# A change to a kernel

A Trainium2 kernel in raw Bass for eight cores. Each change is traced through the code before it is run; then its result is given, and at the end why.

## The inputs

From the reference program:

~~~python
kernel_name = 'mk_seq_postln_d1_jaxref_4096_a620c1'
def setup_inputs(seed: int = 0):
    np.random.seed(seed)
    _w = jnp.asarray
    def _L0_attn_setup():
        import jax, jax.numpy as jnp
        import numpy as np
        from jax import lax
        BLOCK_LEN = 128
        NEG_INF = -1000000000.0
        key = jax.random.key(seed)
        ks = jax.random.split(key, 8)
        N, L, Dm = (2, 8192, 4096)
        W, H, dh = (1024, 16, 64)
        s = lambda fan: 1.0 / np.sqrt(fan)
        return {'inputs': jax.random.normal(ks[0], (N, L, Dm), jnp.float32), 'conv_w': jax.random.normal(ks[1], (3, Dm, 3 * W), jnp.float32) * s(3 * Dm), 'conv_b': jnp.zeros((3 * W,), jnp.float32), 'wq': jax.random.normal(ks[2], (W, H, dh), jnp.float32) * s(W), 'bq': jnp.zeros((H, dh), jnp.float32), 'wk': jax.random.normal(ks[3], (W, H, dh), jnp.float32) * s(W), 'bk': jnp.zeros((H, dh), jnp.float32), 'wv': jax.random.normal(ks[4], (W, H, dh), jnp.float32) * s(W), 'bv': jnp.zeros((H, dh), jnp.float32), 'wo': jax.random.normal(ks[5], (H, dh, W), jnp.float32) * s(H * dh), 'bo': jnp.zeros((W,), jnp.float32), 'proj_w': jax.random.normal(ks[6], (W, Dm), jnp.float32) * s(W), 'proj_b': jnp.zeros((Dm,), jnp.float32)}
    _L0_attn_in = _L0_attn_setup()
    def _L0_ffn_setup():
        import jax, jax.numpy as jnp
        import numpy as np
        B, L, H, Dh, M = (4, 2048, 16, 256, 1024)
        D = H * Dh
        key = jax.random.key(seed)
        kx, ku, kd, kp = jax.random.split(key, 4)
        x = jax.random.normal(kx, (B, L, D), dtype=jnp.float32)
        up = jax.random.normal(ku, (H, Dh, M), dtype=jnp.float32)
        down = jax.random.normal(kd, (H, M, Dh), dtype=jnp.float32)
        perm = jax.random.permutation(kp, D)
        return {'x': x, 'up': up, 'down': down, 'perm': perm}
    _L0_ffn_in = _L0_ffn_setup()
    _d = {
        "L0_attn_inputs": _L0_attn_in["inputs"],
        "L0_attn_conv_w": _L0_attn_in["conv_w"],
        "L0_attn_conv_b": _L0_attn_in["conv_b"],
        "L0_attn_wq": _L0_attn_in["wq"],
        "L0_attn_bq": _L0_attn_in["bq"],
        "L0_attn_wk": _L0_attn_in["wk"],
        "L0_attn_bk": _L0_attn_in["bk"],
        "L0_attn_wv": _L0_attn_in["wv"],
        "L0_attn_bv": _L0_attn_in["bv"],
        "L0_attn_wo": _L0_attn_in["wo"],
        "L0_attn_bo": _L0_attn_in["bo"],
        "L0_attn_proj_w": _L0_attn_in["proj_w"],
        "L0_attn_proj_b": _L0_attn_in["proj_b"],
        "L0_ffn_up": _L0_ffn_in["up"],
        "L0_ffn_down": _L0_ffn_in["down"],
        "L0_ffn_perm": _L0_ffn_in["perm"],
    }
    _x0 = _d["L0_attn_inputs"]
    _d["L0_attn_inputs"] = jax.random.normal(jax.random.fold_in(jax.random.key(seed), 1), (1, 8192, 4096), dtype=_x0.dtype)
    del _x0
    return _d
~~~

## The kernel

This version passes the check below.

~~~python
import numpy as np
import ml_dtypes
import concourse.bass as bass
import concourse.mybir as mybir
from contextlib import ExitStack
from concourse.bass_utils import run_bass_kernel_spmd
F32 = mybir.dt.float32
BF16 = mybir.dt.bfloat16
I32 = mybir.dt.int32
AF = mybir.ActivationFunctionType
ALU = mybir.AluOpType
AX = mybir.AxisListType
NCORE = 8
T = 1024
D = 4096
W = 1024
H = 16
CO = 3072
NB = 8
NG = 8
GROUPS = ([(c, g) for g in range(NG) for c in (0, 1)]
          + [(c, g) for c in range(2, 22) for g in range(NG)]
          + [(22, 4), (22, 5), (23, 4), (22, 6), (23, 5), (22, 7), (23, 6), (22, 1),
             (23, 7), (22, 2), (23, 1), (22, 3), (23, 2), (22, 0), (23, 3), (23, 0)])
FIRST = {c: min(i for i, cg in enumerate(GROUPS) if cg[0] == c) for c in range(24)}
LAST = {c: max(i for i, cg in enumerate(GROUPS) if cg[0] == c) for c in range(24)}
EVAC0 = {LAST[c] + (1 if c == 22 else 2): c for c in range(23)}
EVAC1 = {LAST[c] + (3 if 0 < c < 22 else 2): c for c in range(23)}
SEMS = ['cset', 'ck', 'xst0', 'xst1', 'xst2', 'xst3', 'xst4',
        'wst0', 'wst1', 'wst2', 'wld',
        'dve_v', 'dve_t', 'dve_u', 'act_u', 'pe_u', 'act_a', 'dve_ev',
        'dve_const', 'dve_khz',
        'pe_f', 'act_f',
        'pe_sc', 'dve_red', 'act_exp', 'dve_soft', 'dve_p', 'pe_tp', 'dve_pt',
        'pe_o', 'act_o',
        'xs0', 'xs1', 'xs2', 'yst0', 'yst1', 'yst2',
        'pe_pj', 'dve_s1', 'act_sq', 'pe_st',
        'act_fq', 'pe_fm', 'pe_fe', 'dve_f', 'act_sd',
        'dve_n', 'dve_yp', 'pe_up', 'act_g', 'pe_dn', 'dve_s2', 'act_c', 'pe_s2',
        'dve_lo', 'dve_lt']
SEMS += [f'wl{n}' for n in range(9)] + [f'pwg{n}' for n in range(9)] + [f'yl{n}' for n in range(8)]
SEMS += [f'sct{n}' for n in range(8)]
TASKS = [(h, 0) for h in range(H)] + [(h, 1) for h in range(H - 1, -1, -1)]
NT = len(TASKS)
NR = 24
NW = 9
WSLOT = (5, 4, 0, 1, 2, 3, 6, 7, 8)
RELOAD = H - NW
def wslot(t):
    h, hf = TASKS[t]
    if hf and h < RELOAD:
        owner = H - 1 - (RELOAD - 1 - h)
        return WSLOT[owner % NW], (3 if owner >= NW else 2)
    return WSLOT[h % NW], (2 if h >= NW else 1)
def bf(t, o32, *shape):
    n = int(np.prod(shape))
    ap = t[:, o32:o32 + n // 2].bitcast(BF16)
    return fold(ap, shape)
def f32(t, o32, *shape):
    n = int(np.prod(shape))
    return fold(t[:, o32:o32 + n], shape)
def fold(ap, shape):
    if len(shape) == 1:
        return ap
    names = [f"d{i}" for i in range(len(shape))]
    return ap.rearrange("p (" + " ".join(names) + ") -> p " + " ".join(names),
                        **{n: s for n, s in zip(names, shape)})
class Mem:
    def __init__(self, nc, ent):
        self.nc = nc
        self.dram(nc)
        sb = lambda n, s, d: ent(nc.sbuf_tensor(n, s, d))
        self.c_ident = sb("c_ident", [128, 128], BF16)
        self.c_mask = sb("c_mask", [128, 128], BF16)
        self.c_perm = sb("c_perm", [128, 32], I32)
        self.c_convb = sb("c_convb", [128, 24], F32)
        self.c_bq = sb("c_bq", [128, 8], F32)
        self.c_bqs = sb("c_bqs", [128, 8], F32)
        self.c_bk = sb("c_bk", [128, 8], F32)
        self.c_bv = sb("c_bv", [128, 8], F32)
        self.c_bo = sb("c_bo", [128, 8], F32)
        self.c_ones = sb("c_ones", [128, 64], BF16)
        self.c_onesf = sb("c_onesf", [128, 128], F32)
        self.c_eps = sb("c_eps", [128, 1], F32)
        AR = sb("AR", [128, 52256], F32)
        AR1 = AR[:, 0:16384]
        AR2 = AR[:, 16384:32768]
        AR3 = AR[:, 32768:45056]
        SC = AR[:, 45056:49152]
        SC2 = AR[:, 49152:50720]
        self.PS = ent(nc.psum_tensor("PS", [128, 8, 512], F32))
        self.V = bf(AR, 0, 32, 4, 512)
        self.xstage5 = f32(AR, 32768, 5, 2, 2, 513)
        self.wstage = f32(AR, 45056, 3, 3, 512)
        self.U = bf(AR, 49664, 2, 4, 4, 128)
        self.Uf = bf(AR, 49664, 2, 4, 512)
        self.Uneg = bf(AR, 43264, 2, 4, 128)
        self.Unegf = bf(AR, 43264, 2, 512)
        self.tsum = f32(AR, 51712, 512)
        self.half = sb("half", [128, 512], F32)[:, :]
        self.qh = bf(AR1, 0, 8, 1024)
        self.khLz = f32(AR1, 4096, 4096)
        self.khHz = f32(AR1, 8192, 4096)
        self.khL = bf(AR1, 4096, 8, 1024)
        self.khH = bf(AR1, 8192, 8, 1024)
        self.vh = bf(AR1, 12288, 8, 1024)
        self.R = f32(AR, 0, NR, 2, 512)
        self.Wring = bf(AR, 24576, NW, 4096)
        self.Wup = bf(AR, 24576, NW, 2, 2, 1024)[:, :, 0, :, :]
        self.Wdn = bf(AR, 24576, NW, 2, 8, 256)[:, :, 1, :, :]
        self.yp = bf(AR, 45056, 4, 2, 512)
        self.hid = bf(AR, 43008, 2, 2, 8, 512)[:, :, 0, :, :]
        self.mean = f32(AR, 49168, 2, 512)
        self.rstd = f32(AR, 50192, 2, 512)
        self.sstat = bf(AR, 51216, 2, 2, 512)
        self.xstage = f32(AR, 40960, 3, 2, 513)
        self.s1 = [f32(AR, o, 2, 512) for o in (32768, 33792, 47104)]
        self.s1bf = bf(AR, 48144, 2, 2, 512)
        self.sqbf = bf(AR, 51216, 2, 2, 512)
        self.wq = bf(AR2, 0, 8, 1024)
        self.wk = bf(AR2, 4096, 8, 1024)
        self.wv = bf(AR2, 8192, 8, 1024)
        self.pwq = bf(AR2, 0, 4, 8, 1024)
        self.qkv = bf(AR3, 0, 24, 1024)
        self.o = bf(AR3, 0, 8, 1024)
        self.ao = bf(AR3, 4096, 8, 1024)
        self.wo = bf(AR, 45056, 8, 1024)
        self.pwstage = ([bf(AR, 50720 + 512 * n, 1024) for n in range(3)]
                        + [bf(AR, 40960 + 512 * n, 1024) for n in range(6)])
        self.p = [bf(SC2, 0, 8, 128), bf(self.half, 0, 8, 128)]
        self.pT4 = bf(SC2, 512, 2, 8, 128)
        self.pT2 = bf(SC2, 512, 2, 1024)
        self.nmx = f32(SC2, 1536, 8)
        self.ssum8 = f32(SC2, 1544, 8)
        self.rec8 = f32(SC2, 1552, 8)
        self.flat = self.PS[:, :, :].rearrange("p b n -> p (b n)")
        self.ptbank = self.PS[:, 4, :].bitcast(BF16)
    def dram(self, nc):
        def ein(n, s, d):
            return nc.dram_tensor(n, s, d, kind="ExternalInput")
        self.xeo = ein("xeo", [16, 128, 2, 2, 513], F32)
        self.xT = [ein(f"xT{n}", [D, 513], F32) for n in range(2)]
        self.conv_w = ein("conv_w", [24, NG, 128, 3, 512], F32)
        self.conv_b = ein("conv_b", [128, 24], F32)
        self.d_wq = ein("wq", [W, W], F32)
        self.d_wk = ein("wk", [W, W], F32)
        self.d_wv = ein("wv", [W, W], F32)
        self.d_bq = ein("bq", [128, 8], F32)
        self.d_bk = ein("bk", [128, 8], F32)
        self.d_bv = ein("bv", [128, 8], F32)
        self.d_wo = ein("wo", [W, W], F32)
        self.d_bo = ein("bo", [128, 8], F32)
        self.d_pw = ein("proj_w", [D, W], F32)
        self.d_ffn = ein("ffn", [H, 128, 4096], F32)
        self.d_perm = ein("perm", [128, 32], I32)
        self.d_mask = ein("mask", [128, 128], BF16)
        self.d_ident = ein("ident", [128, 128], BF16)
        self.out = [nc.dram_tensor(f"out{n}", [D, 512], F32, kind="ExternalOutput")
                    for n in range(2)]
        self.y = nc.dram_tensor("y", [8, 128, 2, 512], F32, kind="Internal")
    def bank(self, b):
        return self.PS[:, b, :]
    def pw(self, n):
        return self.pwq[:, n // 8, :, (n % 8) * 128:(n % 8 + 1) * 128]
    def sum1(self, p):
        if p < 16:
            return self.R[:, p, :, :]
        if p < 24:
            return self.s1[(p - 16) % 3]
        return self.R[:, 47 - p, :, :]
    def fbank(self, f):
        return (6 if f >= 24 else 0) + f % 2
    def obank(self):
        return self.PS[:, 5, :].rearrange("p (j n) -> p j n", j=4)
    def scores(self, pr):
        return self.flat[:, pr * 1024:(pr + 1) * 1024]
def qkv(half):
    return ([('q', m, half) for m in range(8)] + [('k', m, half) for m in range(8)]
            + [('v', 4 * half + b, mh) for b in range(4) for mh in range(2)])
PWORD = tuple(range(24, 32)) + tuple(range(24))
def pwbuf(n):
    return (n % 3, n // 3 + 1) if n < 16 else (3 + (n - 16) % 6, (n - 16) // 6 + 1)
def between():
    q1 = qkv(1)
    turn = [('p', n, 0) for n in range(32)]
    seq, ends = qkv(0), []
    for it in range(16):
        if it < 7:
            n = 4 if it < 3 else 3
            seq += q1[:3] + turn[:1] + q1[3:n] + turn[1:2]
            q1 = q1[n:]
        elif it == 7:
            seq += turn[:2]
        else:
            seq += turn[:2] + [('w', it - 8, 0)]
        turn = turn[2:]
        ends.append(len(seq))
    return tuple(seq + [('w', m, 1) for m in range(8)]), tuple(ends)
FILL, FEND = between()
NF = len(FILL)
FTURN = tuple(f for f, e in enumerate(FILL) if e[0] == 'p')
def tensor_prog(t, M, S):
    for i, (c, g) in enumerate(GROUPS):
        t.wait_ge(S['act_u'], i + 1)
        t.wait_ge(S['dve_u'], i + 1)
        if c < 2:
            t.wait_ge(S['dve_v'], 2 * g + 2)
        elif i == 0 or GROUPS[i - 1][0] != c:
            t.wait_ge(S['dve_ev'], 2 * (c - 1))
        for k in range(4):
            if c < 2:
                neg = M.Uneg[:, i % 2, k, :]
                parts = [(0, M.U[:, i % 2, 0, k, :]), (1, M.U[:, i % 2, 2, k, :]),
                         (1, M.U[:, i % 2, 3, k, :]), (2, M.U[:, i % 2, 2, k, :]),
                         (2, neg), (3, M.U[:, i % 2, 1, k, :])]
            else:
                parts = [(j, M.U[:, i % 2, u, k, :]) for j, u in enumerate((0, 2, 3, 1))]
            for n, (j, u) in enumerate(parts):
                again = n > 0 and parts[n - 1][0] == j
                more = n + 1 < len(parts) and parts[n + 1][0] == j
                first = i == FIRST[c] and k == 0
                mm = t.matmul(M.bank((c % 2) * 4 + j), u, M.V[:, g * 4 + k, j, :],
                              start=first and not again,
                              stop=(i == LAST[c] and k == 3 and not more))
        mm.then_inc(S['pe_u'], 1)
    def fill(f):
        kind, a, b = FILL[f]
        bank = M.fbank(f)
        if f >= 2:
            t.wait_ge(S['act_f'], f - 1)
        if f == 24:
            t.wait_ge(S['dve_ev'], 48)
        if kind in 'qkv':
            t.wait_ge(S['wld'], {'q': 16, 'k': 32, 'v': 48}[kind])
            t.wait_ge(S['dve_ev'], 48 if kind == 'v' else 46)
            for k in range(8):
                if kind == 'q':
                    l, r = M.wq[:, k, a * 128:(a + 1) * 128], M.qkv[:, k, b * 512:(b + 1) * 512]
                elif kind == 'k':
                    l, r = M.wk[:, k, a * 128:(a + 1) * 128], M.qkv[:, 8 + k, b * 512:(b + 1) * 512]
                else:
                    l, r = M.qkv[:, 16 + k, a * 128:(a + 1) * 128], M.wv[:, k, b * 512:(b + 1) * 512]
                mm = t.matmul(M.bank(bank), l, r, start=(k == 0), stop=(k == 7))
        elif kind == 'p':
            buf, use = pwbuf(a)
            t.wait_ge(S[f'pwg{buf}'], 16 * use)
            turned = M.bank(bank).bitcast(BF16)
            for k in range(8):
                mm = t.transpose(turned[:, k * 128:(k + 1) * 128],
                                 M.pwstage[buf][:, k * 128:(k + 1) * 128], M.c_ident[:, :])
        else:
            t.wait_ge(S['wld'], 64)
            t.wait_ge(S['act_o'], 16 if b else 8)
            for c in range(8):
                mm = t.matmul(M.bank(bank), M.wo[:, c, a * 128:(a + 1) * 128],
                              M.o[:, c, b * 512:(b + 1) * 512], start=(c == 0), stop=(c == 7))
        mm.then_inc(S['pe_f'], 1)
    def scores(it):
        b, hg, pr = it // 2, it % 2, it % 2
        sc8 = M.scores(pr).rearrange("p (j n) -> p j n", j=8)
        if it == 0:
            t.wait_ge(S['act_f'], 24)
            t.wait_ge(S['dve_khz'], 2)
        if it == 8:
            t.wait_ge(S['act_f'], FEND[6])
        if it >= 2:
            t.wait_ge(S['act_exp'], it - 1)
        for hl in range(8):
            h = hg * 8 + hl
            kh = M.khH if h % 2 else M.khL
            t.matmul(sc8[:, hl, :], M.qh[:, h // 2, b * 128:(b + 1) * 128],
                     kh[:, h // 2, b * 128:(b + 1) * 128],
                     start=(hl % 4 == 0), stop=False)
        for hl in range(8):
            mm = t.matmul(sc8[:, hl, :], M.c_ident[:, :], M.c_mask[:, :],
                          start=False, stop=(hl % 4 == 3))
        mm.then_inc(S['pe_sc'], 1)
    for f in range(24):
        fill(f)
    scores(0)
    for it in range(16):
        b, hg, pr = it // 2, it % 2, it % 2
        f0, f1 = 24 if it == 0 else FEND[it - 1], FEND[it]
        if it < 15:
            scores(it + 1)
        fill(f0)
        t.wait_ge(S['dve_p'], it + 1)
        if it >= 1:
            t.wait_ge(S['dve_pt'], it)
        for hl in range(8):
            mm = t.transpose(M.ptbank[:, hl * 128:(hl + 1) * 128],
                             M.p[pr][:, hl, :], M.c_ident[:, :])
        mm.then_inc(S['pe_tp'], 1)
        fill(f0 + 1)
        t.wait_ge(S['dve_pt'], it + 1)
        if it >= 1:
            t.wait_ge(S['act_o'], it)
        ob = M.obank()
        for hl in range(8):
            h = hg * 8 + hl
            off = (h % 2) * 64
            mm = t.matmul(ob[off:off + 64, hl // 2, :],
                          M.vh[:, b, h * 64:(h + 1) * 64], M.pT4[:, pr, hl, :],
                          start=True, stop=True,
                          tile_position=(0, 64) if h % 2 else None)
        mm.then_inc(S['pe_o'], 1)
        for f in range(f0 + 2, f1):
            fill(f)
    for f in range(FEND[15], NF):
        fill(f)
    def fin_mean(k, bank):
        t.wait_ge(S['act_fq'], k + 1)
        t.matmul(M.bank(bank), M.c_onesf[0:64, :], M.half[0:64, :],
                 start=True, stop=True).then_inc(S['pe_fm'], 1)
    def fin_sq(k, bank):
        if bank == 7:
            t.wait_ge(S['dve_f'], 4 * k + 1)
        t.matmul(M.bank(bank), M.c_onesf[64:128, :], M.half[64:128, :],
                 start=True, stop=True).then_inc(S['pe_fe'], 1)
    def colsums(s, q, first, last):
        for j in range(2):
            t.matmul(M.PS[0:64, 6, :], M.c_ones[:, :], s[:, j, :],
                     start=(first and j == 0), stop=(last and j == 1))
        for j in range(2):
            mm = t.matmul(M.PS[64:128, 6, :], M.c_ones[:, :], q[:, j, :],
                          start=(first and j == 0), stop=(last and j == 1),
                          tile_position=(0, 64))
        return mm
    def stats(p):
        t.wait_ge(S['act_sq'], p + 1)
        if p == 16:
            t.wait_ge(S['act_fq'], 1)
        colsums(M.s1bf[:, p % 2, :, :], M.sqbf[:, p % 2, :, :],
                p % 16 == 0, p % 16 == 15).then_inc(S['pe_st'], 1)
    t.wait_ge(S['act_f'], NF)
    t.wait_ge(S['cset'], 3)
    for i in range(64):
        hf, n = i // 32, i % 32
        if i >= 4:
            t.wait_ge(S['dve_s1'], i - 3)
        for k in range(8):
            mm = t.matmul(M.bank(i % 4), M.pw(n)[:, k, :],
                          M.ao[:, k, hf * 512:(hf + 1) * 512],
                          start=(k == 0), stop=(k == 7))
        mm.then_inc(S['pe_pj'], 1)
        if i % 2 and i >= 5:
            stats((i - 5) // 2)
        if i == 39:
            fin_mean(0, 4)
            fin_sq(0, 5)
    def up(n):
        slot, load = wslot(n)
        t.wait_ge(S[f'wl{slot}'], 16 * load)
        t.wait_ge(S['dve_yp'], n + 1)
        if n == 0:
            t.wait_ge(S['dve_s1'], 64)
        for mp in range(4):
            turn = 4 * n + mp
            if turn >= 2:
                t.wait_ge(S['act_g'], turn - 1)
            for m in range(2):
                col = (2 * mp + m) * 128
                for kc in range(2):
                    mm = t.matmul(M.bank(2 * (turn % 2) + m),
                                  M.Wup[:, slot, kc, col:col + 128], M.yp[:, n % 4, kc, :],
                                  start=(kc == 0), stop=(kc == 1))
            mm.then_inc(S['pe_up'], 1)
    def down(n):
        slot, _ = wslot(n)
        t.wait_ge(S['act_g'], 4 * n + 4)
        if n == 0:
            t.wait_ge(S['dve_f'], 3)
        else:
            t.wait_ge(S['dve_s2'], n)
        for dh in range(2):
            for mc in range(8):
                mm = t.matmul(M.bank(4 + dh), M.Wdn[:, slot, mc, dh * 128:(dh + 1) * 128],
                              M.hid[:, n % 2, mc, :], start=(mc == 0), stop=(mc == 7))
        mm.then_inc(S['pe_dn'], 1)
    def stats2(n):
        t.wait_ge(S['act_c'], n + 1)
        if n % 16 == 0:
            t.wait_ge(S['act_fq'], 2 + n // 16)
        colsums(M.sstat[:, 0, :, :], M.sstat[:, 1, :, :],
                n % 16 == 0, n % 16 == 15).then_inc(S['pe_s2'], 1)
    up(0)
    stats(30)
    stats(31)
    for n in range(NT):
        if n + 1 < NT:
            up(n + 1)
        if n == 17:
            fin_mean(2, 7)
        down(n)
        if n == 2:
            fin_sq(1, 7)
        if n == 0:
            fin_mean(1, 7)
        if n == 17:
            fin_sq(2, 7)
        if n >= 1:
            stats2(n - 1)
    stats2(NT - 1)
    t.wait_ge(S['act_g'], 4 * NT)
    fin_mean(3, 0)
    fin_sq(3, 1)
def vector_prog(v, M, S):
    xst = [S[f'xst{n}'] for n in range(5)]
    wst = [S[f'wst{n}'] for n in range(3)]
    def inputs(xg):
        v.wait_ge(xst[xg % 5], 16 * (xg // 5 + 1))
        e, o = M.xstage5[:, xg % 5, :, 0, :], M.xstage5[:, xg % 5, :, 1, :]
        e0, e1, o0, o1 = e[:, :, 0:512], e[:, :, 1:513], o[:, :, 0:512], o[:, :, 1:513]
        out = M.V[:, 2 * xg:2 * xg + 2, :, :]
        v.tensor_sub(out[:, :, 0, :], e0, e1)
        v.tensor_add(out[:, :, 1, :], o0, e1)
        v.tensor_sub(out[:, :, 2, :], e1, o0)
        v.tensor_sub(out[:, :, 3, :], o1, o0).then_inc(S['dve_v'], 1)
    nt = 0
    gathered = M.qkv.rearrange("p c (b r n) -> p c b r n", b=8, r=2)
    def half_out(c, sign, r, last_u):
        nonlocal nt
        ps = [M.bank((c % 2) * 4 + j) for j in range(4)]
        v.wait_ge(S['act_a'], c + 1)
        v.wait_ge(S['dve_u'], last_u)
        v.wait_ge(S['dve_ev'], 2 * c + r)
        v.scalar_tensor_tensor(M.tsum, ps[2], sign, M.half,
                               ALU.mult, ALU.add).then_inc(S['dve_t'], 1)
        nt += 1
        v.wait_ge(S['dve_t'], nt)
        v.tensor_add(gathered[:, c, :, r, :],
                     M.tsum.rearrange("p (b n) -> p b n", b=8),
                     ps[3 if r else 0].rearrange("p (b n) -> p b n", b=8)
                     ).then_inc(S['dve_ev'], 1)
    for i, (c, g) in enumerate(GROUPS):
        if i == 16:
            v.wait_ge(S['ck'], 128)
            v.tensor_scalar_mul(M.c_bqs[:, :], M.c_bq[:, :], 0.125).then_inc(S['dve_const'], 1)
        if c == 0:
            inputs(2 * g)
        if c == 1:
            inputs(2 * g + 1)
        w = M.wstage[:, i % 3, :, :]
        v.wait_ge(wst[i % 3], 16 * (i // 3 + 1))
        if i:
            v.wait_ge(S['dve_u'], i)
        n_out = sum(e < i for e in EVAC0) + sum(e < i for e in EVAC1)
        if n_out:
            v.wait_ge(S['dve_ev'], n_out)
        if c < 2:
            if i >= 2:
                v.wait_ge(S['pe_u'], i - 1)
            v.tensor_add(M.Uf[:, i % 2, 2, :], w[:, 0, :], w[:, 1, :]).then_inc(S['dve_u'], 1)
            continue
        v.tensor_add(M.tsum, w[:, 0, :], w[:, 1, :]).then_inc(S['dve_t'], 1)
        nt += 1
        if i >= 2:
            v.wait_ge(S['pe_u'], i - 1)
        v.wait_ge(S['dve_t'], nt)
        v.tensor_add(M.Uf[:, i % 2, 2, :], M.tsum, w[:, 2, :])
        v.tensor_sub(M.Uf[:, i % 2, 3, :], M.tsum, w[:, 2, :]).then_inc(S['dve_u'], 1)
        if i in EVAC0:
            half_out(EVAC0[i], 0.5, 0, i + 1)
        if i in EVAC1:
            half_out(EVAC1[i], -0.5, 1, i + 1)
    v.wait_ge(S['pe_u'], GROUPS.index((23, 1)) + 1)
    v.memset(M.khLz[64:128, :], 0).then_inc(S['dve_khz'], 1)
    v.wait_ge(S['pe_u'], GROUPS.index((23, 2)) + 1)
    v.memset(M.khHz[0:64, :], 0).then_inc(S['dve_khz'], 1)
    half_out(23, 0.5, 0, len(GROUPS))
    half_out(23, -0.5, 1, len(GROUPS))
    def row_max(it):
        v.wait_ge(S['pe_sc'], it + 1)
        v.reduce_max(M.nmx[:, it % 2:it % 2 + 1], M.scores(it % 2), axis=AX.X,
                     negate=True).then_inc(S['dve_red'], 1)
    row_max(0)
    for it in range(16):
        pr = it % 2
        v.wait_ge(S['act_exp'], it + 1)
        if it:
            v.wait_ge(S['dve_p'], it)
        v.reduce_sum(M.ssum8, M.p[pr], axis=AX.X).then_inc(S['dve_soft'], 1)
        v.wait_ge(S['dve_soft'], 2 * it + 1)
        v.reciprocal(M.rec8, M.ssum8).then_inc(S['dve_soft'], 1)
        v.wait_ge(S['dve_soft'], 2 * it + 2)
        v.tensor_mul(M.p[pr], M.p[pr],
                     M.rec8.unsqueeze(2).broadcast_to([128, 8, 128])).then_inc(S['dve_p'], 1)
        if it < 15:
            row_max(it + 1)
        v.wait_ge(S['pe_tp'], it + 1)
        if it >= 2:
            v.wait_ge(S['pe_o'], it - 1)
        v.tensor_copy(M.pT2[:, pr, :].bitcast(I32),
                      M.ptbank.bitcast(I32)).then_inc(S['dve_pt'], 1)
    two = lambda ap: ap.unsqueeze(1).broadcast_to([128, 2, 512])
    def fin(k, bank_m):
        mean, rstd = M.mean[:, k % 2, :], M.rstd[:, k % 2, :]
        v.wait_ge(S['pe_fm'], k + 1)
        v.tensor_copy(mean, M.bank(bank_m)).then_inc(S['dve_f'], 1)
        v.wait_ge(S['dve_f'], 4 * k + 1)
        v.tensor_mul(rstd, mean, mean).then_inc(S['dve_f'], 1)
    def fin_var(k, bank_e):
        rstd = M.rstd[:, k % 2, :]
        v.wait_ge(S['pe_fe'], k + 1)
        v.wait_ge(S['dve_f'], 4 * k + 2)
        v.tensor_sub(rstd, M.bank(bank_e), rstd).then_inc(S['dve_f'], 1)
    def fin_rstd(k):
        rstd = M.rstd[:, k % 2, :]
        v.wait_ge(S['act_sd'], k + 1)
        v.reciprocal(rstd, rstd).then_inc(S['dve_f'], 1)
    n_norm, normed = 0, {}
    def centre(n):
        nonlocal n_norm
        hf = n // 16
        r = M.R[:, n % NR, :, :]
        if n < NR:
            v.wait_ge(S['dve_s1'], 2 * (n if n < 16 else 47 - n) + 2)
        else:
            v.wait_ge(S[f'yl{n % 8}'], 16)
        v.wait_ge(S['dve_f'], 4 * hf + 4)
        v.tensor_sub(r, r, two(M.mean[:, hf, :])).then_inc(S['dve_n'], 1)
        v.wait_ge(S['dve_n'], n_norm + 1)
        v.tensor_mul(r, r, two(M.rstd[:, hf, :])).then_inc(S['dve_n'], 1)
        n_norm += 2
        normed[n] = n_norm
    def norm(n):
        if n not in normed:
            centre(n)
        if n >= 4:
            v.wait_ge(S['pe_up'], 4 * (n - 3))
        v.wait_ge(S['dve_n'], normed[n])
        v.tensor_copy(M.yp[:, n % 4, :, :], M.R[:, n % NR, :, :]).then_inc(S['dve_yp'], 1)
    def add(n):
        r = M.R[:, n % NR, :, :]
        v.wait_ge(S['pe_dn'], n + 1)
        v.wait_ge(S['dve_yp'], n + 1)
        v.tensor_add(r, M.PS[:, 4:6, :], r).then_inc(S['dve_s2'], 1)
    def lnout(u):
        hf = u // 16
        r = M.R[:, u % NR, :, :]
        v.wait_ge(S['act_c'], u + 1)
        v.wait_ge(S['dve_s2'], u + 1)
        v.wait_ge(S['dve_f'], 4 * (2 + hf) + 4)
        v.tensor_sub(r, r, two(M.mean[:, hf, :])).then_inc(S['dve_lt'], 1)
        v.wait_ge(S['dve_lt'], u + 1)
        v.tensor_mul(r, r, two(M.rstd[:, hf, :])).then_inc(S['dve_lo'], 1)
    for i in range(64):
        p, j = i // 2, i % 2
        v.wait_ge(S['pe_pj'], i + 1)
        v.wait_ge(S[f'xs{p % 3}'], 32 * (p // 3 + 1))
        dst = M.sum1(p)[:, j, :]
        if j == 0 and 19 <= p < 24:
            v.wait_ge(S[f'yst{(p - 16) % 3}'], 16 * ((p - 16) // 3))
            v.wait_ge(S['act_sq'], p - 2)
        v.scalar_tensor_tensor(dst, M.bank(i % 4), M.xstage[:, p % 3, j, 512:513],
                               M.xstage[:, p % 3, j, 0:512],
                               ALU.add, ALU.add).then_inc(S['dve_s1'], 1)
        if i == 42:
            fin(0, 4)
            fin_var(0, 5)
        if i == 46:
            fin_rstd(0)
        if i in (50, 54, 58):
            norm((i - 50) // 4)
    for n in range(NT):
        if n == 17:
            fin(2, 7)
            fin_var(2, 7)
        add(n)
        if n == 18:
            fin_rstd(2)
        if n + 3 < NT:
            norm(n + 3)
        if n == 1:
            fin(1, 7)
        if n == 2:
            fin_var(1, 7)
        if n == 4:
            fin_rstd(1)
        if 5 <= n < 13:
            centre(n + 11)
        if n >= 19:
            lnout(n - 19)
    lnout(13)
    lnout(14)
    fin(3, 0)
    fin_var(3, 1)
    lnout(15)
    fin_rstd(3)
    for u in range(16, NT):
        lnout(u)
def scalar_prog(s, M, S):
    wst = [S[f'wst{n}'] for n in range(3)]
    def half(c):
        s.wait_ge(S['pe_u'], LAST[c] + 1)
        if c == 0:
            s.wait_ge(S['ck'], 128)
        if c >= 1:
            s.wait_ge(S['dve_ev'], 2 * c)
        s.activation(M.half, M.bank((c % 2) * 4 + 1), AF.Identity,
                     bias=M.c_convb[:, c:c + 1], scale=0.5).then_inc(S['act_a'], 1)
    for i, (c, g) in enumerate(GROUPS):
        s.wait_ge(wst[i % 3], 16 * (i // 3 + 1))
        if i >= 2:
            s.wait_ge(S['pe_u'], i - 1)
        if c < 2:
            s.activation(M.Unegf[:, i % 2, :], M.wstage[:, i % 3, 2, :], AF.Identity, scale=-1.0)
            s.activation(M.Uf[:, i % 2, 3, :], M.wstage[:, i % 3, 2, :], AF.Identity)
        s.activation(M.Uf[:, i % 2, 0:2, :], M.wstage[:, i % 3, 0:2, :],
                     AF.Identity).then_inc(S['act_u'], 1)
        if i in EVAC0:
            half(EVAC0[i])
    half(23)
    s.wait_ge(S['dve_const'], 1)
    def fill(f):
        kind, a, b = FILL[f]
        bk, cols = M.bank(M.fbank(f)), slice(b * 512, (b + 1) * 512)
        s.wait_ge(S['pe_f'], f + 1)
        if kind == 'q':
            op = s.activation(M.qh[:, a, cols], bk, AF.Identity,
                              bias=M.c_bqs[:, a:a + 1], scale=0.125)
        elif kind == 'k':
            s.activation(M.khL[0:64, a, cols], bk[0:64, :], AF.Identity,
                         bias=M.c_bk[0:64, a:a + 1])
            op = s.activation(M.khH[64:128, a, cols], bk[64:128, :], AF.Identity,
                              bias=M.c_bk[64:128, a:a + 1])
        elif kind == 'v':
            op = s.activation(M.vh[:, a, cols], bk, AF.Identity)
        elif kind == 'p':
            op = s.activation(M.pw(PWORD[a]), bk.bitcast(BF16).rearrange("p (k n) -> p k n", k=8),
                              AF.Identity)
        else:
            op = s.activation(M.ao[:, a, cols], bk, AF.Identity, bias=M.c_bo[:, a:a + 1])
        op.then_inc(S['act_f'], 1)
    def exp(it):
        s.wait_ge(S['dve_red'], it + 1)
        if it >= 2:
            s.wait_ge(S['pe_tp'], it - 1)
        s.activation(M.p[it % 2].rearrange("p a b -> p (a b)"), M.scores(it % 2),
                     AF.Exp, bias=M.nmx[:, it % 2:it % 2 + 1]).then_inc(S['act_exp'], 1)
    for f in range(24):
        fill(f)
    exp(0)
    for it in range(16):
        b, hg = it // 2, it % 2
        f0, f1 = 24 if it == 0 else FEND[it - 1], FEND[it]
        fill(f0)
        if it < 15:
            exp(it + 1)
        fill(f0 + 1)
        s.wait_ge(S['pe_o'], it + 1)
        for j in range(hg * 4, hg * 4 + 4):
            op = s.activation(M.o[:, j, b * 128:(b + 1) * 128], M.obank()[:, j % 4, :],
                              AF.Identity, bias=M.c_bv[:, j:j + 1])
        op.then_inc(S['act_o'], 1)
        for f in range(f0 + 2, f1):
            fill(f)
    for f in range(FEND[15], NF):
        fill(f)
    def fin_copy(k):
        if k < 2:
            s.wait_ge(S['pe_st'], 16 * (k + 1))
        else:
            s.wait_ge(S['pe_s2'], 16 * (k - 1))
        if k >= 1:
            s.wait_ge(S['pe_fe'], k)
        s.activation(M.half, M.bank(6), AF.Identity,
                     scale=1.0 / (64 * D)).then_inc(S['act_fq'], 1)
    def fin_sqrt(k):
        rstd = M.rstd[:, k % 2, :]
        s.wait_ge(S['dve_f'], 4 * k + 3)
        s.activation(rstd, rstd, AF.Sqrt, bias=M.c_eps[:, :]).then_inc(S['act_sd'], 1)
    for p in range(32):
        s.wait_ge(S['dve_s1'], 2 * p + 2)
        if p >= 2:
            s.wait_ge(S['pe_st'], p - 1)
        src = M.sum1(p)
        s.activation(M.s1bf[:, p % 2, :, :], src, AF.Identity)
        s.activation(M.sqbf[:, p % 2, :, :], src,
                     AF.Square).then_inc(S['act_sq'], 1)
        if p == 16:
            fin_copy(0)
        if p == 21:
            fin_sqrt(0)
    def gelu(n):
        for mp in range(4):
            s.wait_ge(S['pe_up'], 4 * n + mp + 1)
            if n >= 2:
                s.wait_ge(S['pe_dn'], n - 1)
            s.activation(M.hid[:, n % 2, 2 * mp:2 * mp + 2, :],
                         M.PS[:, 2 * (mp % 2):2 * (mp % 2) + 2, :],
                         AF.Gelu).then_inc(S['act_g'], 1)
    gelu(0)
    fin_copy(1)
    gelu(1)
    for n in range(NT):
        if n == 16:
            fin_copy(2)
        if n + 2 < NT:
            gelu(n + 2)
        if n == 3:
            fin_sqrt(1)
        if n == 17:
            fin_sqrt(2)
        s.wait_ge(S['dve_s2'], n + 1)
        if n >= 1:
            s.wait_ge(S['pe_s2'], n)
        s.activation(M.sstat[:, 0, :, :], M.R[:, n % NR, :, :], AF.Identity)
        s.activation(M.sstat[:, 1, :, :], M.R[:, n % NR, :, :],
                     AF.Square).then_inc(S['act_c'], 1)
    fin_copy(3)
    fin_sqrt(3)
def gpsimd_prog(g, M, S):
    g.memset(M.c_ones[:, :], 1.0).then_inc(S['cset'], 1)
    g.memset(M.c_onesf[:, :], 1.0).then_inc(S['cset'], 1)
    g.memset(M.c_eps[:, :], 1e-5).then_inc(S['cset'], 1)
    for dst, src in [(M.c_ident, M.d_ident), (M.c_mask, M.d_mask),
                     (M.c_perm, M.d_perm), (M.c_convb, M.conv_b), (M.c_bq, M.d_bq),
                     (M.c_bk, M.d_bk), (M.c_bv, M.d_bv), (M.c_bo, M.d_bo)]:
        g.dma_start(dst[:, :], src[:, :]).then_inc(S['ck'], 16)
    wmat = lambda d: d.ap().rearrange("(c p) m -> p c m", p=128)
    for n, (dst, src) in enumerate([(M.wq, M.d_wq), (M.wk, M.d_wk), (M.wv, M.d_wv)]):
        g.wait_ge(S['pe_u'], GROUPS.index((23, 4 + n)) + 1)
        if n:
            g.wait_ge(S['wld'], 16 * n)
        g.dma_start(dst, wmat(src)).then_inc(S['wld'], 16)
    rows = lambda n: bass.IndirectOffsetOnAxis(ap=M.c_perm[:, n:n + 1], axis=0)
    def residual(p):
        hf = p // 16
        if p >= 3:
            g.wait_ge(S['dve_s1'], 2 * (p - 2))
        for j in range(2):
            g.indirect_dma_start(M.xstage[:, p % 3, j, :], None, M.xT[hf][:, :],
                                 rows(2 * (p % 16) + j)).then_inc(S[f'xs{p % 3}'], 16)
    def turn(n):
        buf, use = pwbuf(n)
        if n >= 22:
            g.wait_ge(S['pe_f'], FTURN[n - 6] + 1)
        elif n >= 16:
            g.wait_ge(S['pe_f'], FEND[6])
        elif n >= 3:
            g.wait_ge(S['pe_f'], FTURN[n - 3] + 1)
        g.indirect_dma_start(M.pwstage[buf], None, M.d_pw[:, :],
                             rows(PWORD[n])).then_inc(S[f'pwg{buf}'], 16)
    g.wait_ge(S['dve_ev'], 48)
    g.wait_ge(S['wld'], 48)
    g.dma_start(M.wo, wmat(M.d_wo)).then_inc(S['wld'], 16)
    for n in range(32):
        turn(n)
    g.wait_ge(S['pe_f'], FTURN[31] + 1)
    for p in range(3):
        residual(p)
    def weights(n):
        slot, _ = wslot(n)
        g.dma_start(M.Wring[:, slot, :], M.d_ffn[TASKS[n][0], :, :]).then_inc(S[f'wl{slot}'], 16)
    def scatter(u):
        h, hf = TASKS[u]
        g.wait_ge(S['dve_lo'], u + 1)
        if u >= 8:
            g.wait_ge(S[f'sct{u % 8}'], 32 * (u // 8))
        for j in range(2):
            g.indirect_dma_start(
                M.out[hf][:, :],
                bass.IndirectOffsetOnAxis(ap=M.c_perm[:, 2 * h + j:2 * h + j + 1], axis=0),
                M.R[:, u % NR, j, :], None).then_inc(S[f'sct{u % 8}'], 16)
    for p in range(3, 32):
        residual(p)
        if p == 6:
            g.wait_ge(S['pe_f'], NF)
            weights(0)
        if p == 31:
            for n in range(3):
                g.wait_ge(S[f'yst{n}'], 16 * (2 if n == 2 else 3))
            g.wait_ge(S['act_sq'], 24)
            weights(1)
    g.wait_ge(S['pe_pj'], 56)
    weights(2)
    weights(3)
    g.wait_ge(S['pe_pj'], 64)
    for n in range(4, 8):
        weights(n)
    g.wait_ge(S['dve_s1'], 64)
    weights(8)
    for n in range(NT):
        g.wait_ge(S['pe_dn'], n + 1)
        if n + NW < H:
            weights(n + NW)
        if n >= 16 and n - 16 < RELOAD:
            weights(n + NW)
        if n >= 19:
            scatter(n - 19)
    for u in range(13, NT):
        scatter(u)
    for n in range(8):
        g.wait_ge(S[f'sct{n}'], 32 * 4)
def sync_prog(y, M, S):
    xst = [S[f'xst{n}'] for n in range(5)]
    wst = [S[f'wst{n}'] for n in range(3)]
    def inputs(xg):
        if xg >= 5:
            y.wait_ge(S['dve_v'], xg - 4)
        y.dma_start(M.xstage5[:, xg % 5, :, :, :], M.xeo[xg, :, :, :, :]).then_inc(xst[xg % 5], 16)
    for i, (c, g) in enumerate(GROUPS):
        if c < 2:
            inputs(2 * g + c)
        if i >= 3:
            y.wait_ge(S['act_u'], i - 2)
            y.wait_ge(S['dve_u'], i - 2)
        y.dma_start(M.wstage[:, i % 3, :, :], M.conv_w[c, g, :, :, :]).then_inc(wst[i % 3], 16)
    for p in range(16, 24):
        n = (p - 16) % 3
        y.wait_ge(S['dve_s1'], 2 * p + 2)
        y.dma_start(M.y[p - 16, :, :, :], M.s1[n]).then_inc(S[f'yst{n}'], 16)
    for n in range(3):
        y.wait_ge(S[f'yst{n}'], 16 * (2 if n == 2 else 3))
    for n in range(NR, NT):
        y.wait_ge(S[f'sct{n - NR}'], 32)
        y.dma_start(M.R[:, n % NR, :, :],
                    M.y[TASKS[n][0], :, :, :]).then_inc(S[f'yl{n % 8}'], 16)
def build_nc():
    nc = bass.Bass("TRN2", target_bir_lowering=False)
    es = ExitStack()
    M = Mem(nc, es.enter_context)
    S = {n: es.enter_context(nc.semaphore(n)) for n in SEMS}
    with nc.Block() as block:
        @block.tensor
        def _(t):
            tensor_prog(t, M, S)
        @block.vector
        def _(v):
            vector_prog(v, M, S)
        @block.scalar
        def _(s):
            scalar_prog(s, M, S)
        @block.gpsimd
        def _(g):
            gpsimd_prog(g, M, S)
        @block.sync
        def _(y):
            sync_prog(y, M, S)
    return nc
def kernel(**inputs):
    x = np.ascontiguousarray(
        np.asarray(inputs["L0_attn_inputs"], np.float32).reshape(8192, D))
    gpad = np.zeros((8320, D), np.float32)
    gpad[1:8193] = x
    tok = np.arange(T).reshape(NB, 64, 2).transpose(0, 2, 1).reshape(-1)
    order = tok[:128]
    causal = order[:, None] >= order[None, :]
    mask = np.where(causal, np.float32(0.0), np.float32(-1e9))
    ident = np.eye(128, dtype=ml_dtypes.bfloat16)
    def get(n, *shape):
        return np.asarray(inputs["L0_" + n], np.float32).reshape(*shape)
    def cols(n, c):
        return np.ascontiguousarray(get(n, c, 128).T)
    common = {
        "conv_w": np.ascontiguousarray(
            get("attn_conv_w", 3, NG, 4, 128, 24, 128)[[0, 2, 1]]
            .transpose(4, 1, 3, 0, 2, 5)).reshape(24, NG, 128, 3, 512),
        "conv_b": cols("attn_conv_b", 24),
        "wq": np.ascontiguousarray(get("attn_wq", W, W)),
        "wk": np.ascontiguousarray(get("attn_wk", W, W)),
        "wv": np.ascontiguousarray(get("attn_wv", W, W)),
        "bq": cols("attn_bq", 8),
        "bk": cols("attn_bk", 8),
        "bv": cols("attn_bv", 8),
        "wo": np.ascontiguousarray(get("attn_wo", W, W)),
        "bo": cols("attn_bo", 8),
        "proj_w": np.ascontiguousarray(get("attn_proj_w", W, D).T),
        "ffn": np.ascontiguousarray(np.concatenate(
            [get("ffn_up", H, 2, 128, 1024).transpose(0, 2, 1, 3).reshape(H, 128, 2048),
             get("ffn_down", H, 8, 128, 256).transpose(0, 2, 1, 3).reshape(H, 128, 2048)],
            axis=2)),
        "perm": np.ascontiguousarray(np.asarray(inputs["L0_ffn_perm"], np.int32).reshape(32, 128).T),
        "mask": mask.astype(ml_dtypes.bfloat16),
        "ident": ident,
    }
    in_maps = []
    for c in range(NCORE):
        m = dict(common)
        xc = gpad[c * T:c * T + 1026].reshape(513, 2, 16, 2, 128)
        m["xeo"] = np.ascontiguousarray(xc.transpose(2, 4, 3, 1, 0))
        for n in range(2):
            xt = x[c * T + tok[n * 512:(n + 1) * 512]].T
            m[f"xT{n}"] = np.ascontiguousarray(
                np.concatenate([xt, get("attn_proj_b", D, 1)], axis=1))
        in_maps.append(m)
    nc = build_nc()
    res = run_bass_kernel_spmd(nc, in_maps, core_ids=list(range(NCORE)))
    full = np.empty((8192, D), np.float32)
    for c in range(NCORE):
        for n in range(2):
            full[c * T + tok[n * 512:(n + 1) * 512]] = res.results[c][f"out{n}"].T
    return full.reshape(1, 8192, D)
~~~

## The check

Each version is built for the chip and then run in the instruction-level simulator with its race detector on. The run must end, and the outputs must be finite and agree with the reference within bounds. A version can fail by a data race, a semaphore race, a deadlock, NaN or inf, wrong values, a read of memory that it has not written, or a refusal by the build. The simulator fills memory that was never written with NaN and refuses most reads of bytes that still belong to an earlier tile. The race detector takes semaphore waits and drains, with what follows from them, as order. Queue order serves between TensorE's matmuls and transposes, except in the row-tile case below; on another engine it does not order a compute instruction's write after an earlier compute instruction's read, whatever the distance. It also counts as data races, when nothing orders them, two engines on one PSUM bank and 32-partition quadrant, reads included; two matmuls from different row tiles of one tiling mode into one bank and quadrant; and two Pool instructions in which different Q7 cores both read or both write the same 16 partitions, the cores being counted from each operand's start partition. A wait on an engine's compute instruction covers its earlier compute instructions. Most reads of SBUF or PSUM bytes last written under another tensor's name are refused, padding included.

## Change 1, to the kernel above

~~~diff
--- before.py
+++ after.py
@@ -169,7 +169,7 @@
             return self.s1[(p - 16) % 3]
         return self.R[:, 47 - p, :, :]
     def fbank(self, f):
-        return (6 if f >= 24 else 0) + f % 2
+        return (6 if f >= 16 else 0) + f % 2
     def obank(self):
         return self.PS[:, 5, :].rearrange("p (j n) -> p j n", j=4)
     def scores(self, pr):
@@ -182,6 +182,7 @@
     return (n % 3, n // 3 + 1) if n < 16 else (3 + (n - 16) % 6, (n - 16) // 6 + 1)
 def between():
     q1 = qkv(1)
+    q1 = [e for m in range(8) for e in (q1[m], q1[8 + m])] + q1[16:]
     turn = [('p', n, 0) for n in range(32)]
     seq, ends = qkv(0), []
     for it in range(16):
@@ -192,12 +193,13 @@
         elif it == 7:
             seq += turn[:2]
         else:
-            seq += turn[:2] + [('w', it - 8, 0)]
+            seq += turn[:1] + [('w', it - 8, 0)] + turn[1:2]
         turn = turn[2:]
         ends.append(len(seq))
     return tuple(seq + [('w', m, 1) for m in range(8)]), tuple(ends)
 FILL, FEND = between()
 NF = len(FILL)
+FQK1 = max(f for f, e in enumerate(FILL) if e[0] in 'qk') + 1
 FTURN = tuple(f for f, e in enumerate(FILL) if e[0] == 'p')
 def tensor_prog(t, M, S):
     for i, (c, g) in enumerate(GROUPS):
@@ -259,10 +261,10 @@
         b, hg, pr = it // 2, it % 2, it % 2
         sc8 = M.scores(pr).rearrange("p (j n) -> p j n", j=8)
         if it == 0:
-            t.wait_ge(S['act_f'], 24)
+            t.wait_ge(S['act_f'], 16)
             t.wait_ge(S['dve_khz'], 2)
         if it == 8:
-            t.wait_ge(S['act_f'], FEND[6])
+            t.wait_ge(S['act_f'], FQK1)
         if it >= 2:
             t.wait_ge(S['act_exp'], it - 1)
         for hl in range(8):
@@ -276,13 +278,16 @@
                           start=False, stop=(hl % 4 == 3))
         mm.then_inc(S['pe_sc'], 1)
     for f in range(24):
+        if f == 20:
+            scores(0)
+        if f == 22:
+            scores(1)
         fill(f)
-    scores(0)
     for it in range(16):
         b, hg, pr = it // 2, it % 2, it % 2
         f0, f1 = 24 if it == 0 else FEND[it - 1], FEND[it]
-        if it < 15:
-            scores(it + 1)
+        if it < 14:
+            scores(it + 2)
         fill(f0)
         t.wait_ge(S['dve_p'], it + 1)
         if it >= 1:
@@ -293,6 +298,10 @@
         mm.then_inc(S['pe_tp'], 1)
         fill(f0 + 1)
         t.wait_ge(S['dve_pt'], it + 1)
+        if it == 0:
+            t.wait_ge(S['act_f'], 24)
+        if it == 8:
+            t.wait_ge(S['act_f'], FEND[6])
         if it >= 1:
             t.wait_ge(S['act_o'], it)
         ob = M.obank()
@@ -474,6 +483,7 @@
         v.reduce_max(M.nmx[:, it % 2:it % 2 + 1], M.scores(it % 2), axis=AX.X,
                      negate=True).then_inc(S['dve_red'], 1)
     row_max(0)
+    row_max(1)
     for it in range(16):
         pr = it % 2
         v.wait_ge(S['act_exp'], it + 1)
@@ -485,8 +495,8 @@
         v.wait_ge(S['dve_soft'], 2 * it + 2)
         v.tensor_mul(M.p[pr], M.p[pr],
                      M.rec8.unsqueeze(2).broadcast_to([128, 8, 128])).then_inc(S['dve_p'], 1)
-        if it < 15:
-            row_max(it + 1)
+        if it < 14:
+            row_max(it + 2)
         v.wait_ge(S['pe_tp'], it + 1)
         if it >= 2:
             v.wait_ge(S['pe_o'], it - 1)
@@ -639,14 +649,15 @@
         s.activation(M.p[it % 2].rearrange("p a b -> p (a b)"), M.scores(it % 2),
                      AF.Exp, bias=M.nmx[:, it % 2:it % 2 + 1]).then_inc(S['act_exp'], 1)
     for f in range(24):
+        if f == 22:
+            exp(0)
         fill(f)
-    exp(0)
     for it in range(16):
         b, hg = it // 2, it % 2
         f0, f1 = 24 if it == 0 else FEND[it - 1], FEND[it]
-        fill(f0)
         if it < 15:
             exp(it + 1)
+        fill(f0)
         fill(f0 + 1)
         s.wait_ge(S['pe_o'], it + 1)
         for j in range(hg * 4, hg * 4 + 4):
~~~

### Trace

1. The diff, hunk by hunk.
- `fbank`: fills 16..23 move from banks 0/1 to banks 6/7.
- `between`: the second half's q and k entries are interleaved, v entries stay behind them.
- `between`, it >= 8: the `w` entry moves between the two turns. `FQK1` is new; `FTURN` is derived from the new list.
- PE `scores`: waits become `act_f` 16 (it 0) and `FQK1` (it 8).
- PE schedule: `scores(0)` before fill 20, `scores(1)` before fill 22, then `scores(it + 2)`.
- PE PV product: new waits `act_f` 24 at it 0 and `FEND[6]` at it 8.
- DVE: `row_max(1)` up front, then `row_max(it + 2)`.
- ACT: `exp(0)` before fill 22; `exp(it + 1)` before `fill(f0)`.

2. The list in numbers. `qkv(0)` gives f 0..7 q, 8..15 k, 16..23 v. Trips 0..2 have 6 entries, so FEND is 30, 36, 42. Trips 3..6 have 5: 47, 52, 57, 62. Trip 7 has 2: 64. Trips 8..15 have 3: 67 up to 88. NF is 96, with eight `w` at the tail. Trips 0..2 take 12 q/k entries, trip 3 takes three at f 42, 43, 44, and trip 4 starts with the last one, k7, at f 47. So `FQK1` = 48, and the last q is f 44. All v of half 1 lie at or below f 59.

3. Do banks 6/7 still hold convolution sums at f 16? Chunk 23 uses banks 4..7; `half_out(23, ...)` reads 6, 4 and 7, and ACT `half(23)` reads 5. Fill 16 is of kind `v`, and its line is `t.wait_ge(S['dve_ev'], 48 if kind == 'v' else 46)`. 48 is the last `half_out`, which itself waited on `act_a` 24. The old guard at f == 24 is redundant. Reuse at f 18 waits `act_f` 17, so fill 16 is evacuated; f 24 waits `act_f` 23, which covers fill 22 in bank 6. No bank is shared with a live reader.

4. `scores(0)` writes banks 0 and 1. Their last users are now fills 14 and 15, and `act_f` 16 says both were evacuated. It also says that q and k of half 0 are in `qh`, `khL`, `khH`; the zero halves come with `dve_khz` 2. `scores(1)` writes banks 2 and 3, last read by `half_out(22, ...)`, covered by `dve_ev` 46 at fill 0. It reads heads 8..15 over columns 0..127, written by the same sixteen fills. ACT meanwhile reads banks 6/7 for v. Could `scores(0)` hang on the memsets? DVE issues those before `half_out(23)` and they need only `pe_u`, so no.

5. The start on three queues. PE reaches fill 22 with `act_f` 21 and fill 23 with `act_f` 22. ACT does fills 0..21, then `exp(0)`, needing `dve_red` 1. DVE's `row_max(0)` needs `pe_sc` 1, issued before fill 20. So fill 22 on ACT is not starved: fill 22 on PE waits only on fills that ACT does before `exp(0)`. `row_max(1)` needs `pe_sc` 2, issued before fill 22, and no act wait. No cycle arises here.

6. What do early `exp` writes land on? `p[0]` is AR 49152..49664, the tail of `wstage`. `exp(0)` follows `dve_red` 1, which covers DVE's earlier reads of `wstage`, and `pe_sc` behind it follows PE's waits on `act_u` for ACT's own reads. `p[1]` is `half`, last read in `half_out(23)`; DVE issued that before `row_max(0)` and `dve_red` 2 covers it. `nmx` sits at 50688 inside `U`; `row_max` waits on `pe_sc`, which covers PE's earlier reads of `U`.

7. Steady state, trip 0. PE `scores(2)` waits `act_exp` 1, so banks 0/1 have been read by `exp(0)`, which had itself waited for `row_max(0)`. DVE trip 0 waits `act_exp` 1, normalises `p[0]`, then `row_max(2)` overwrites `nmx` column 0: its reader `exp(0)` is covered by that same wait. Middle trip 6: `scores(8)` waits `act_exp` 7, issued by ACT in trip 5; `row_max(8)` overwrites column 0 after `act_exp` 7; `exp(7)` in ACT trip 6 waits `dve_red` 8 from DVE trip 5 and `pe_tp` 6 from PE trip 5, so `p[1]` is free of the transposes of 5. Last: `scores(15)` and `row_max(15)` fall in trip 13, `exp(15)` in trip 14. Sixteen of each are issued.

8. Does the reordering inside a trip close a circle? In trip it, PE `fill(f0)` needs `act_f` f0-1, which ACT did before `exp(it + 1)`. `fill(f0 + 1)` needs ACT's `fill(f0)`, which follows `exp(it + 1)`; that exp needs `dve_red` it+2, produced in DVE's previous trip. DVE's `row_max(it + 2)` stands ahead of its `pe_tp` wait and needs `scores(it + 2)`, the first thing PE does in the trip, whose `act_exp` it+1 came in ACT's previous trip. Each wait points backwards.

9. `scores(8)` reads half 1 of `qh` and `kh`. `t.wait_ge(S['act_f'], FQK1)` is 48, so f 47 is evacuated. PE has issued fills through 56 by trip 6, and ACT trips up to 5 cover them, so the wait is met. The PV products lost the old early cover for `vh`; it 0 now waits 24, it 8 waits 62, and both stand before the matmuls. ACT needs no later PV to reach either count, since fill 23 precedes `exp(1)` and fill 61 belongs to trip 6.

10. Does interleaving let a turn overwrite weights still needed? Turns 0..7 go to words 24..31, the group at AR2 12288, outside `wq`, `wk`, `wv`. Turn 8 writes word 0 over `wq`; it is f 50, and ACT waits `pe_f` 51, past the last q at f 44. Words 8..15, over `wk`, start with turn 16 in trip 8, past k7 at f 47. Words 16..23, over `wv`, start in trip 12.

11. The moved `w`. At it 8, f 64 is a turn, 65 is `w` 0, 66 a turn. `fill(65)` now precedes PV(8) and waits `act_o` 8, produced by ACT in trip 7 after PV(7); already on its way. It reads `o` columns 0..511, complete at that count. `ao` overlays k chunks, whose reads ended at f 47. The `pwstage` buffers 3..8 overlay the v chunks; turns from 16 wait `pe_f` 62, and turns from 22 wait on `FTURN[n - 6]`, same buffer. `FTURN[31]` becomes 87, so the first `residual` waits `pe_f` 88 and its `xstage` bytes are free.

12. Operands: matmul shapes, `exp` and `reduce_max` forms are unchanged, and a TensorE output stays within one bank. The Trainium skill's PSUM page requires ordering per bank and quadrant; steps 3, 4 and 7 give that for every moved access. Each score bank gets its first `start` at hl 0 or 4 after its readers are done, so its accumulation is sound.

13. Weighing. No unordered pair, no circle and no stale bytes turned up. The riskiest new access is `scores(0)` into banks 0/1 amid the v fills, closed by `t.wait_ge(S['act_f'], 16)` together with `fbank`'s move at f >= 16; next is PV reading `vh`, closed by the added `act_f` waits. The forecast is that the version passes.

Verdict before the run: it passes the check (chance of passing: 93 in 100).

### Result

The version passed the check. It also gave the right result on a Trainium2 chip.

## Why change 1 passed

A near version failed with a data race:

~~~text
PsumBankConflict: PSUM bank conflict (core 0): Activation READ(PS) and the earlier PE WRITE(PS) both use PSUM bank 0, partitions 0-31, and nothing orders them: the earlier instruction is PE instruction #3372 and engine Activation is only synchronized with PE instructions through #3352.
Prior Instruction I-3911 :  PE Matmult out=[dt.float32@PS_set+384:[[4096, 128], [1, 128]]] in=[dt.bfloat16@c_mask_set:[[128, 128], [1, 128]], dt.bfloat16@c_ident_set:[[128, 128], [1, 128]]] start_tensor_calc=False stop_tensor_calc=True tile_size=(128, 128) tile_position=(0, 0) 
[cut]
~~~

From that version to this one:

~~~diff
--- before.py
+++ after.py
@@ -170,5 +170,5 @@
         return self.R[:, 47 - p, :, :]
     def fbank(self, f):
-        return (6 if f >= 24 else 0) + f % 2
+        return (6 if f >= 16 else 0) + f % 2
     def obank(self):
         return self.PS[:, 5, :].rearrange("p (j n) -> p j n", j=4)
~~~

The place most easily broken is `scores(0)`, now issued before fill 20 among the v fills. Its `t.wait_ge(S['act_f'], 16)` covers only the evacuation of fills 0..15. That is enough because `return (6 if f >= 16 else 0) + f % 2` puts fills 16..23 in banks 6/7, so the last users of banks 0/1 are fills 14 and 15. Banks 6/7 are free by then: a v fill waits `dve_ev` 48.

The near version keeps `f >= 24`. Fills 16..23 then stay in banks 0/1. Before `scores(0)`, fill 19 has waited only for `act_f` 18, so fill 18's evacuation from bank 0 is open. The message shows a PE mask matmul at `PS_set+384`, bank 0, and an Activation read ordered only through #3352. From #3352 to #3372 are 20 instructions: eight of fill 19 and twelve of `scores(0)`, up to the mask for hl 3, if waits carry no number. The reader is therefore likely `fill(18)` on ACT, waiting `pe_f` 19.

The deciding rule is in the PSUM skill page and the message: two engines on one bank and quadrant need an order, reads included.

The trace in hindsight. The forecast was right. Steps 3 and 4 decided it: the bank move, the `dve_ev` 48 cover and `act_f` 16; step 13 named the same access as riskiest. One step is false. Step 8 says "`fill(f0 + 1)` needs ACT's `fill(f0)`"; the code waits `act_f` f - 1, so `fill(f0 + 1)` needs count f0, which ends at fill f0 - 1. The first to need ACT's `fill(f0)` is fill f0 + 2. The true wait is weaker, so the absence of a circle stands. The pass settles the deadlock doubts of steps 5, 8 and 9 in the simulator, and the chip run gave the right result. No step rested on left-out lines.

To carry over. When matmuls are issued earlier into PSUM banks that other work rotates through, list which entries still use those banks at the new place, and check that the awaited evacuation count reaches the last of them, or that later entries have moved to other free banks.
